# A change to a kernel

A Trainium2 kernel in raw Bass. Each change is traced through the code before it is run; then its result is given, and at the end why.

## The inputs

From the reference program:

~~~python
kernel_name = 'mk_gnn_resnorm_d2_gnn_r8_2e002e'
~~~

The reference program's inputs, by name, type and shape:

~~~text
x: float32 [12500, 64]
src: int32 [200000]
dst: int32 [200000]
edge_attr_64: float32 [200000, 64]
edge_weight1: float32 [200000, 1]
L0_gnn_W: float32 [64, 64]
L0_gnn_b: float32 [64]
L0_gnn_eps: float32 []
L1_gnn_W1: float32 [129, 64]
L1_gnn_b1: float32 [64]
L1_gnn_W2: float32 [64, 64]
L1_gnn_b2: float32 [64]
~~~

## The kernel

This version passes the check below. Parts that the changes do not touch are left out, as marked.

~~~python
from contextlib import ExitStack
import concourse.bass as bass
from concourse import mybir
F32 = mybir.dt.float32
I32 = mybir.dt.int32
U8 = mybir.dt.uint8
ALU = mybir.AluOpType
ACT = mybir.ActivationFunctionType
AX = mybir.AxisListType
P = 128
D = 64
N = 12500
E = 200000
TILES = 8
GROUP = P * TILES
RING = 7
TURNS = -(-E // (GROUP * RING))
GROUPS = TURNS * RING
E_PAD = GROUPS * GROUP
LAST_EDGES = E - (GROUPS - 1) * GROUP
LAST_TILES = -(-LAST_EDGES // P)
WIN = 96
BLK = 7
BANK_ROWS = 4
BATCH = P * BLK
BATCHES = -(-N // BATCH)
N_PAD = BATCHES * BATCH
COLS = N_PAD + WIN
HALF = GROUPS // 2
LN_EPS = 1e-5
# ... lines 31 to 42 stand in the diff
def build(nc, x, xT_in_dram, src, src_row, dst, dst_cols_in, dst_row, ea, ew, W, b, eps, W1, b1, W2, b2, out):
    ctx = ExitStack()
    with ctx:
        def sb(name, shape, dt=F32):
            return ctx.enter_context(nc.sbuf_tensor(name, shape, dt))
        def ps(name, cols):
            return ctx.enter_context(nc.psum_tensor(name, [P, cols], F32))
        def sem(name):
            return ctx.enter_context(nc.semaphore(name))
        def ring_sem(name):
# ... lines 53 to 59 stand in the diff
        lane_i = sb("lane_i", [WIN, 1], I32)
# ... lines 61 to 72 stand in the diff
        low_g = sb("low_g", [HALF, 2])
        high_g = sb("high_g", [HALF, 2])
        diag = sb("diag", [HALF, 4, HALF])
        low_all = sb("low_all", [P, GROUPS])
# ... lines 77 to 82 stand in the diff
        batch_end = sb("batch_end", [P, BATCHES])
        is_final = sb("is_final", [P, TURNS, BATCHES])
        n_final = sb("n_final", [P, TURNS])
        final_i = sb("final_i", [P, TURNS + 1], I32)
        nodes0 = sb("nodes0", [P, COLS])
        sum0 = nodes0[0:D]
# ... lines 89 to 97 stand in the diff
        gat = sb("gat", [P, RING, TILES * D])
        msg = sb("msg", [P, RING, TILES, D + 1])
        hot = sb("hot", [P, RING, TILES, WIN])
        B_win = sb("B_win", [WIN + 1, RING, D])
        hotT = attr[0:WIN + 1, 0:4, :].rearrange("p (w h) (j q) -> p w (h j) q", w=2, q=P)
# ... lines 103 to 109 stand in the diff
        std = sb("std", [P, BLK])
        rstd = sb("rstd", [P, BLK])
        x1_b = sb("x1_b", [P, BLK, D])
        x1T = sb("x1T", [D + 1, BLK, P])
        AB_b = sb("AB_b", [P, 2, BLK, D])
# ... lines 115 to 121 stand in the diff
        rows_in = sem("rows_in")
        xT_in = sem("xT_in")
        pick_src_in = sem("pick_src_in")
        pick_bytes_made = sem("pick_bytes_made")
        pick_bytes_out = sem("pick_bytes_out")
        pick_off_in = sem("pick_off_in")
        dst_in = sem("dst_in")
        ident_made = sem("ident_made")
        zeros_made = sem("zeros_made")
        dve_setup = sem("dve_setup")
        pe_setup = sem("pe_setup")
        sums_cleared = sem("sums_cleared")
        windows_known = sem("windows_known")
        window_moved = sem("window_moved")
        idx_in = ring_sem("idx_in")
        gathered = ring_sem("gathered")
        hot_made = ring_sem("hot_made")
        added = ring_sem("added")
        msg_made = ring_sem("msg_made")
        seg_done = ring_sem("seg_done")
# ... lines 142 to 147 stand in the diff
        far_made = ring_sem("far_made")
        hotT_made = ring_sem("hotT_made")
        B_spread = ring_sem("B_spread")
        picked = ring_sem("picked")
        res_in = sem("res_in")
        hT_made = sem("hT_made")
        proj_done = sem("proj_done")
        y_made = sem("y_made")
        stats_made = sem("stats_made")
        var_made = sem("var_made")
        std_made = sem("std_made")
# ... lines 159 to 171 stand in the diff
        def src_v(t, u):
            return src[bass.ds(edges(t, u), GROUP)].rearrange("(p j) -> p j", p=P)
        def ea_v(t, u):
            return ea[bass.ds(edges(t, u), GROUP), :].rearrange("(p j) d -> p (j d)", p=P)
        def ew_v(t, u):
            return ew[0:1, bass.ds(edges(t, u), GROUP)]
        def dst_row_v(t, u):
# ... lines 179 to 186 stand in the diff
            return sums[:, bass.ds(s * BATCH, BATCH)].rearrange("k (p c) -> k c p", p=P)
# ... lines 188 to 193 stand in the diff
                            min_val=1, max_val=COLS // WIN)
        def window_start(eng, k, t, u):
            low = eng.value_load(low_i[0:1, bass.ds(t * RING + u, 1)], min_val=0, max_val=N_PAD - 1)
            start = start_regs[eng.engine]
            eng.reg_mov(start, low + k * WIN)
# ... lines 199 to 211 stand in the diff
                    for col in cols:
                        eng.lower_ap(col)
                    for e, col in zip(edges_of, cols):
                        ins = copy(turned[:, SLOTS[u], e:e + 1], col)
# ... lines 216 to 222 stand in the diff
            for ring in rings:
                for u in range(RING):
                    eng.sem_inc(ring[u], 1)
        def turn_no(eng, k, t):
            return eng.snap(k * TURNS + t + 1)
        def each_turn(eng, layer, n_pass, body, batch, after_pass=None):
            with eng.Fori(0, n_pass) as k:
                with eng.Fori(0, TURNS) as t:
                    own = turn_no(eng, k, t)
                    m = turn_no(eng, k + n_pass, t) if layer else own
                    body(k, t, m, own)
                    last = k + 1 >= n_pass
                    before = eng.value_load(final_i[0:1, bass.ds(t, 1)], min_val=0, max_val=BATCHES)
                    after = eng.value_load(final_i[0:1, bass.ds(t + 1, 1)], min_val=0, max_val=BATCHES)
                    first = eng.snap(before * last, min_val=0, max_val=BATCHES)
                    end = eng.snap(after * last, min_val=0, max_val=BATCHES)
                    with eng.If(end > first):
                        with eng.Fori(first, end) as s:
                            batch(s, s + layer * BATCHES, m)
                        carry_wait(eng)
# ... lines 243 to 246 left out
        def _(sp):
            def load_groups0(k):
                with sp.Fori(0, TURNS) as t:
                    m = turn_no(sp, k, t)
                    for u in range(RING):
                        sp.wait_ge(added[u], m)
                        sp.dma_start(idx[:, u, :], src_v(t, u)).then_inc(idx_in[u], 16)
                        sp.dma_start(attr[:, u, :], ea_v(t, u)).then_inc(attr_in[u], 16)
            load_groups0(0)
            n_pass = passes(sp)
            with sp.If(n_pass > 1):
# ... lines 258 to 273 stand in the diff
                        sp.dma_start(B_win[0:WIN, u, :], B_dram[bass.ds(start, WIN), :]).then_inc(B_in[u], 16)
                        v, c = last_user(u, own)
                        sp.wait_ge(B_spread[v], c)
                        sp.dma_start(dst_cols(u).rearrange("p j q -> p (j q)"), dst_row_v(t, u)
                                     ).then_inc(dst_spread[u], 16)
                        sp.dma_start(hotT[WIN:WIN + 1, u % 2].rearrange("p j q -> p (j q)"), ew_v(t, u)
                                     ).then_inc(ew_in[u], 16)
        @block.gpsimd
        def _(pool):
            pool.memset(ident[:], 0.0).then_inc(ident_made, 1)
            pool.iota(iota_i[:], pattern=[[1, WIN]], base=0, channel_multiplier=0).then_inc(ident_made, 1)
            pool.iota(lane_i[:], pattern=[[0, 1]], base=0, channel_multiplier=1).then_inc(ident_made, 1)
            pool.wait_ge(ident_made, 3)
            pool.affine_select(out=ident[:], in_=ident[:], compare_op=ALU.not_equal, fill=1.0, base=0,
                               pattern=[[-1, P]], channel_multiplier=1).then_inc(ident_made, 1)
            def gather_group(table, m, u, tiles):
                pool.wait_ge(idx_in[u], m * 16)
                pool.wait_ge(msg_made[u], m)
                carry_wait(pool)
                for j in range(tiles):
                    pool.indirect_dma_start(
# ... lines 295 to 329 stand in the diff
            act.wait_ge(zeros_made, 1)
            act.dma_start(W1AB[D:D + 1, D:2 * D], zeros[0:1, 0:D]).then_inc(weights_in, 16)
            act.dma_start(W2_65[0:D, :], W2).then_inc(weights_in, 16)
            act.dma_start(W2_65[D:D + 1, :], b2).then_inc(weights_in, 16)
            act.dma_start(tables[0][:, 0:N_PAD], xT_in_dram).then_inc(xT_in, 16)
# ... lines 335 to 342 stand in the diff
            for c in range(0, COLS, ZERO_COLS):
                ins = act.activation(sum1[:, c:c + ZERO_COLS], zeros[0:D + 1, :], ACT.Copy)
            ins.then_inc(sums_cleared, 1)
            def relu(m, u):
                act.wait_ge(added[u], m + 1)
                act.wait_ge(seg_done[u], m)
                act.activation(msg[:, u, :, 0:D], gat[:, u, :].rearrange("p (j d) -> p j d", d=D),
                               ACT.Relu).then_inc(msg_made[u], 1)
# ... lines 351 to 356 stand in the diff
                for u in range(RING):
# ... lines 358 to 377 stand in the diff
            each_turn(act, 0, n_pass, turn0, batch0)
            def make_hotT(t, own, u):
                act.wait_ge(dst_spread[u], own * 16)
                act.activation(hotT[0:WIN, u % 2], dst_cols(u), ACT.Abs, bias=node_behind[:, bass.ds(t * RING + u, 1)]
                               ).then_inc(far_made[u], 1)
                act.wait_ge(far_made[u], own)
                act.activation(hotT[0:WIN, u % 2], hotT[0:WIN, u % 2], ACT.Relu, bias=ones[0:WIN, 0:1], scale=-1.0
                               ).then_inc(hotT_made[u], 1)
            def turn1(k, t, m, own):
                make_hotT(t, own, 0)
                for u in range(RING):
                    if u + 1 < RING:
                        make_hotT(t, own, u + 1)
                    relu(m, u)
                    pick_columns(act, copy_column, ACT_PICKED, 1, t, u)
            def window_on(k):
# ... lines 394 to 405 stand in the diff
            first_credit(pe, seg_done, B_spread)
            pe.wait_ge(ident_made, 4)
            pe.wait_ge(dve_setup, 3)
            for h in range(2):
                pe.matmul(sum_ps[h][:, 0:HALF], ones[0:HALF, :], diag[:, h, :], start=True, stop=True)
# ... lines 411 to 417 stand in the diff
                v, c = last_user(u, m)
                pe.wait_ge(sum_kept[v], c)
                for j in range(TILES):
# ... lines 421 to 478 stand in the diff
            pe.wait_ge(edge_row_in, 16 * RING)
            def spread_B(m, own, u):
                pe.wait_ge(hotT_made[u], own)
                pe.wait_ge(ew_in[u], own * 16)
                pe.wait_ge(B_in[u], own * 16)
                v, c = last_user(u, m)
# ... lines 485 to 509 stand in the diff
            dve.memset(sum0[:, 0:COLS // 4], 0.0)
            dve.wait_ge(rows_in, 16)
            dve.tensor_reduce(low_g[:], dst_rows, AX.X, ALU.min)
            dve.tensor_reduce(high_g[:], dst_rows, AX.X, ALU.max).then_inc(dve_setup, 1)
            dve.wait_ge(ident_made, 4)
            dve.wait_ge(dve_setup, 2)
            for h in range(2):
                dve.tensor_scalar(diag[:, h, :], ident[0:HALF, 0:HALF], low_g[:, h:h + 1], None, ALU.mult)
                ins = dve.tensor_scalar(diag[:, 2 + h, :], ident[0:HALF, 0:HALF], high_g[:, h:h + 1], None,
                                        ALU.mult)
            ins.then_inc(dve_setup, 1)
            dve.tensor_scalar(batch_end[:], iota_i[:, 0:BATCHES], 1.0, float(BATCH), ALU.add, ALU.mult)
            dve.tensor_copy(lane[:], lane_i[:])
# ... lines 523 to 529 stand in the diff
                ins = dve.tensor_copy(low_all[:, h * HALF:(h + 1) * HALF], sum_ps[h][:, 0:HALF])
            ins.then_inc(dve_setup, 1)
            dve.wait_ge(dve_setup, 4)
            for h in range(2):
                ins = dve.tensor_tensor(span[:, h * HALF:(h + 1) * HALF], z_ps[h][:, 0:HALF],
                                        low_all[:, h * HALF:(h + 1) * HALF], ALU.subtract)
            dve.tensor_copy(low_i[:], low_all[:])
            dve.tensor_scalar(node_behind[:], low_all[0:WIN, :], lane[:, 0:1], -1.0, ALU.add, ALU.mult)
            dve.tensor_reduce(low_behind[:, 0, 0:TURNS], low_all[:].rearrange("p (t u) -> p t u", u=RING),
                              AX.X, ALU.min).then_inc(dve_setup, 1)
            dve.wait_ge(dve_setup, 5)
            dve.tensor_reduce(span_max[:], span[:], AX.X, ALU.max)
            for n in range(STEPS):
                now, then = n % 2, 1 - n % 2
                dve.tensor_tensor(low_behind[:, then, 0:TURNS], low_behind[:, now, 0:TURNS],
                                  low_behind[:, now, 2 ** n:2 ** n + TURNS], ALU.min).then_inc(dve_setup, 1)
                dve.wait_ge(dve_setup, 6 + n)
            dve.tensor_tensor(is_final[:],
                              low_behind[:, STEPS % 2, 1:TURNS + 1].unsqueeze(2).to_broadcast([P, TURNS, BATCHES]),
                              batch_end[:].unsqueeze(1).to_broadcast([P, TURNS, BATCHES]), ALU.is_ge
                              ).then_inc(dve_setup, 1)
            dve.tensor_copy(span_i[:], span_max[:])
            dve.wait_ge(dve_setup, 6 + STEPS)
            dve.tensor_reduce(n_final[:], is_final[:], AX.X, ALU.add).then_inc(dve_setup, 1)
            dve.wait_ge(pick_src_in, 16 * PICKS)
# ... lines 555 to 568 stand in the diff
                dve.tensor_tensor(
                    hot[:, u],
                    dst_rel[:, bass.ds(t * RING + u, 1), :].rearrange("p g j -> p (g j)").unsqueeze(2)
# ... lines 572 to 589 stand in the diff
                                             op0=ALU.max, op1=ALU.add).then_inc(y_made, 1)
                else:
                    dve.tensor_tensor(y[:], proj, x_b[:], ALU.add).then_inc(y_made, 1)
                dve.wait_ge(y_made, c + 1)
                for r in range(BLK):
                    ins = dve.bn_stats(stats[:, r, :], y[:, r, :])
                ins.then_inc(stats_made, 1)
                dve.wait_ge(stats_made, c + 1)
                carry_wait(dve)
                for r in range(BLK):
                    ins = dve.bn_aggr(mean_var[:, r, :], stats[:, r, :])
                ins.then_inc(var_made, 1)
                dve.wait_ge(std_made, c + 1)
                dve.reciprocal(rstd[:], std[:]).then_inc(rstd_made, 1)
                dve.wait_ge(rstd_made, c + 1)
                dve.wait_ge(stored, stored_before)
                for r in range(BLK):
# ... lines 607 to 645 stand in the diff
            def move_nodes(k):
# ... lines 647 to 674 stand in the diff
           L1_gnn_W2, L1_gnn_b2):
    import numpy as np
    import concourse.bacc as bacc
    from concourse.bass_utils import run_bass_kernel_spmd
    def padded(a, rows, value=0):
        a = np.ascontiguousarray(a)
        return np.concatenate([a, np.full((rows - a.shape[0],) + a.shape[1:], value, a.dtype)])
    def edges_padded(a, value=0):
        a = padded(a, E_PAD, value)
        last = a[-GROUP:].reshape(TILES, P, *a.shape[1:])
        a[-GROUP:] = last.swapaxes(0, 1).reshape(GROUP, *a.shape[1:])
# ... lines 686 to 697 stand in the diff
        "dst_row": edge_rows(dst, N),
        "ea": edges_padded(edge_attr_64),
        "ew": edge_rows(edge_weight1),
        "W": np.ascontiguousarray(L0_gnn_W),
        "b": row(L0_gnn_b),
        "eps": row(L0_gnn_eps),
        "W1": np.ascontiguousarray(L1_gnn_W1),
        "b1": row(L1_gnn_b1),
        "W2": np.ascontiguousarray(L1_gnn_W2),
        "b2": row(L1_gnn_b2),
    }
    arrays = {f"in_{name}": a for name, a in arrays.items()}
# ... lines 710 to 716 left out
~~~

## The check

Each version is built for the chip and then run in the instruction-level simulator with its race detector on. The run must end, and the outputs must be finite and agree with the reference within bounds. A version can fail by a data race, a semaphore race, a deadlock, NaN or inf, wrong values, a read of memory that it has not written, or a refusal by the build. The simulator fills memory that was never written with NaN and refuses most reads of bytes that still belong to an earlier tile.

## Change 1, to the kernel above

~~~diff
--- before.py
+++ after.py
@@ -31,12 +31,16 @@
 ZERO_COLS = 790
 STEPS = 5
 CHUNK = 16
-ACT_PICKED = {5: (0, 0, 1, 1, 2, 2, 3, 4)}
-PICKED = ACT_PICKED
-SLOTS = {u: i for i, u in enumerate(PICKED)}
-PICKS = len(PICKED)
-assert all(v < u and len(steps) * CHUNK == P for u, steps in PICKED.items() for v in steps)
-assert PICKS * TURNS <= P and COLS >= PICKS * TURNS * P
+IDX_BEHIND = 4
+VEC_PICKED = ({3: (0, 0, 0, 1, 1, 1, 2, 2), 6: (2, 3, 3, 3, 4, 4, 5, 5)},
+              {3: (0, 0, 0, 1, 1, 1, 2, 2), 6: (2, 3, 3, 3, 4, 4, 5, 5)})
+ACT_PICKED = ({},
+              {})
+PICKED = tuple({**vec, **act} for vec, act in zip(VEC_PICKED, ACT_PICKED))
+SLOTS = {u: i for i, u in enumerate(sorted({*PICKED[0], *PICKED[1]}))}
+PICKS = len(SLOTS)
+assert all(v < u and len(steps) * CHUNK == P for picks in PICKED for u, steps in picks.items() for v in steps)
+assert WIN + PICKS <= P and COLS >= TURNS * P
 assert HALF <= P and N < N_PAD and COLS % ZERO_COLS == 0 and TURNS < 2 ** STEPS and BATCHES <= WIN
 def last_user(u, m):
     return (u - 2, m + 1) if u >= 2 else (RING - 1 - (RING - 1 - u) % 2, m)
@@ -53,7 +57,7 @@
             return [sem(f"{name}{u}") for u in range(RING)]
         A_dram = nc.dram_tensor("A_dram", (N_PAD, D), F32).ap()
         B_dram = nc.dram_tensor("B_dram", (COLS, D), F32).ap()
-        pick_dram = nc.dram_tensor("pick_dram", (PICKS * TURNS, P), I32).ap()
+        pick_dram = nc.dram_tensor("pick_dram", (TURNS, PICKS, P), I32).ap()
         x1_dram = nc.dram_tensor("x1_dram", (N_PAD, D), F32).ap()
         ident = sb("ident", [P, P])
         iota_i = sb("iota_i", [P, WIN], I32)
@@ -61,12 +65,13 @@
         lane = sb("lane", [WIN, 1])
         ones = sb("ones", [P, P])
         zeros = sb("zeros", [P, ZERO_COLS])
-        W_in = sb("W_in", [D, D])
-        WT65 = sb("WT65", [D + 1, D])
+        W_in = sb("W_in", [D, 2, D])
+        W_sum_x = sb("W_sum_x", [2 * D, D])
+        b_in = sb("b_in", [1, BLK, D])
         W1AB = sb("W1AB", [D + 1, 2 * D])
         W2_65 = sb("W2_65", [D + 1, D])
-        eps_in = sb("eps_in", [D, 1])
-        one_eps = sb("one_eps", [D, 1])
+        eps_in = sb("eps_in", [2 * D, 1])
+        one_eps = sb("one_eps", [2 * D, 1])
         ln_eps = sb("ln_eps", [P, 1])
         dst_i = sb("dst_i", [P, GROUPS, TILES], I32)
         dst_rel = sb("dst_rel", [P, GROUPS, TILES])
@@ -77,6 +82,7 @@
         span = sb("span", [P, GROUPS])
         span_max = sb("span_max", [P, 1])
         low_i = sb("low_i", [P, GROUPS], I32)
+        start_off = sb("start_off", [1, TURNS, RING + 1], I32)
         node_behind = sb("node_behind", [WIN, GROUPS])
         span_i = sb("span_i", [P, 1], I32)
         low_behind = sb("low_behind", [P, 2, TURNS + 2 ** (STEPS - 1)])
@@ -89,9 +95,9 @@
         tables = (nodes0[D:2 * D], nodes0[0:D])
         nodes1 = sb("nodes1", [P, COLS])
         sum1 = nodes1[0:D + 1]
-        pick_off = nodes1[WIN:WIN + 1, :].bitcast(I32)
-        pick_src = sb("pick_src", [PICKS * TURNS, P], I32)
-        pick_bytes = sb("pick_bytes", [PICKS * TURNS, P], I32)
+        pick_off = nodes1[WIN:WIN + PICKS, 0:TURNS * P].bitcast(I32)
+        pick_src = sb("pick_src", [TURNS, PICKS, P], I32)
+        pick_bytes = sb("pick_bytes", [TURNS, PICKS, P], I32)
         turned = sb("turned", [D, PICKS, P])
         idx = sb("idx", [P, RING, TILES], I32)
         attr = sb("attr", [P, RING, TILES * D])
@@ -103,7 +109,7 @@
         dst_rows = hot.ap().rearrange("p u j q -> p (u j q)")[0:HALF, 0:2 * GROUP].rearrange(
             "p (h e) -> p h e", h=2).bitcast(I32)
         x_b = sb("x_b", [P, BLK, D])
-        hT = sb("hT", [D + 1, BLK, P])
+        hT = sb("hT", [2 * D, BLK, P])
         y = sb("y", [P, BLK, D])
         stats = sb("stats", [P, BLK, 6])
         mean_var = sb("mean_var", [P, BLK, 2])
@@ -115,7 +121,7 @@
         sum_ps = [ps(f"sum_ps{w}", 512) for w in range(2)]
         z_ps = [ps(f"z_ps{w}", 512) for w in range(2)]
         wide_ps = [ps(f"wide_ps{w}", 1024) for w in range(2)]
-        window = wide_ps[1][:, BATCH:BATCH + WIN]
+        window = wide_ps[1][:, 512:512 + WIN]
         waits_carried = sem("waits_carried")
         weights_in = sem("weights_in")
         edge_row_in = sem("edge_row_in")
@@ -142,6 +148,7 @@
         sum_kept = ring_sem("sum_kept")
         attr_in = ring_sem("attr_in")
         attr_up = ring_sem("attr_up")
+        picked_up = ring_sem("picked_up")
         ew_in = ring_sem("ew_in")
         B_in = ring_sem("B_in")
         dst_spread = ring_sem("dst_spread")
@@ -159,13 +166,12 @@
         rstd_made = sem("rstd_made")
         norm_made = sem("norm_made")
         stored = sem("stored")
-        x_turned = sem("x_turned")
         x1_turned = sem("x1_turned")
         x1T_made = sem("x1T_made")
         AB_done = sem("AB_done")
-        AB_low_copied = sem("AB_low_copied")
-        AB_high_copied = sem("AB_high_copied")
-        AT_done = sem("AT_done")
+        AB_copied = sem("AB_copied")
+        AT_low_done = sem("AT_low_done")
+        AT_high_done = sem("AT_high_done")
         AT_kept = sem("AT_kept")
         def edges(t, u):
             return (t * RING + u) * GROUP
@@ -179,8 +185,8 @@
             return dst_row[0:1, bass.ds(edges(t, u), GROUP)].to_broadcast([WIN, GROUP])
         def dst_cols(u):
             return hotT[0:WIN, u % 2].bitcast(I32)
-        def tiles_gathered(u):
-            return TILES - 1 if u in PICKED else TILES
+        def tiles_gathered(layer, u):
+            return TILES - 1 if u in PICKED[layer] else TILES
         def batch_v(dram, s):
             return dram[bass.ds(s * BATCH, BATCH), :].rearrange("(p c) d -> p c d", p=P)
         def cols_v(sums, s):
@@ -188,6 +194,7 @@
         def AB_part(first, end):
             return (wide_ps[0][:, first * 2 * D:end * 2 * D].rearrange("p (r a d) -> p r a d", a=2, d=D),
                     AB_b[:, :, first:end, :].rearrange("p a r d -> p r a d"))
+        AT_parts = ((wide_ps[1], 0, BANK_ROWS), (wide_ps[0], BANK_ROWS, BLK))
         def passes(eng):
             eng.wait_ge(windows_known, 1)
             return eng.snap(eng.value_load(span_i[0:1, 0:1], min_val=0, max_val=N_PAD - 1) // WIN + 1,
@@ -199,13 +206,13 @@
             eng.reg_alu(start, start, N_PAD, op=ALU.min)
             return eng.snap(start, min_val=0, max_val=N_PAD)
         def pick_columns(eng, copy, picked_here, layer, t, step):
-            for u, steps in picked_here.items():
+            for u, steps in picked_here[layer].items():
                 for c, at in enumerate(steps):
                     if at != step:
                         continue
                     edges_of = range(c * CHUNK, (c + 1) * CHUNK)
                     places = [eng.alloc_register(f"place{layer}_{u}_{e}") for e in edges_of]
-                    eng.load(places, pick_off[:, bass.ds(t * P + (SLOTS[u] * TURNS * P + c * CHUNK), CHUNK)])
+                    eng.load(places, pick_off[SLOTS[u]:SLOTS[u] + 1, bass.ds(t * P + c * CHUNK, CHUNK)])
                     cols = [tables[layer].bitcast(U8)[
                         :, bass.ds(eng.snap(place, donate=True, min_val=0, max_val=4 * (N - 1), out_of_modulus=4), 4)
                     ].bitcast(F32) for place in places]
@@ -216,7 +223,7 @@
                     if c + 1 == len(steps):
                         ins.then_inc(picked[u], 1)
         ALL_STORED = 16 * (1 + 3 * BATCHES)
-        start_regs = {eng.engine: eng.alloc_register("window_start") for eng in (nc.sync, nc.vector)}
+        start_regs = {nc.sync.engine: nc.sync.alloc_register("window_start")}
         def carry_wait(eng):
             eng.sem_inc(waits_carried, 1)
         def first_credit(eng, *rings):
@@ -258,16 +265,21 @@
                 with sp.Fori(1, n_pass) as k:
                     load_groups0(k)
                 carry_wait(sp)
-            for u in range(RING):
-                sp.wait_ge(added[u], n_pass * TURNS + 1)
-            carry_wait(sp)
+            def load_idx(t, u, m):
+                sp.wait_ge(added[u], m)
+                sp.dma_start(idx[:, u, :], src_v(t, u)).then_inc(idx_in[u], 16)
+            for v in range(RING - IDX_BEHIND):
+                load_idx(0, v, n_pass * TURNS + 1)
             with sp.Fori(0, n_pass) as k:
                 with sp.Fori(0, TURNS) as t:
                     own = turn_no(sp, k, t)
                     m = turn_no(sp, k + n_pass, t)
                     for u in range(RING):
-                        sp.wait_ge(added[u], m)
-                        sp.dma_start(idx[:, u, :], src_v(t, u)).then_inc(idx_in[u], 16)
+                        v = (u - IDX_BEHIND) % RING
+                        if u < IDX_BEHIND:
+                            load_idx(t, v, m)
+                        else:
+                            load_idx(t + 1, v, m + 1)
                         start = window_start(sp, k, t, u)
                         sp.wait_ge(stored, ALL_STORED)
                         sp.wait_ge(B_spread[u], own)
@@ -295,35 +307,38 @@
                         out=gat[:, u, j * D:(j + 1) * D], out_offset=None, in_=table[:, :],
                         in_offset=bass.IndirectOffsetOnAxis(ap=idx[:, u, j:j + 1], axis=0),
                     ).then_inc(gathered[u], 16 if j + 1 < tiles else 16 * (TILES + 1 - tiles))
-            def gather_pass(table, k):
+            def gather_pass(layer, k):
+                table = A_dram if layer else x
                 with pool.Fori(0, TURNS - 1) as t:
                     for u in range(RING):
-                        gather_group(table, turn_no(pool, k, t), u, tiles_gathered(u))
+                        gather_group(table, turn_no(pool, k, t), u, tiles_gathered(layer, u))
                 m = turn_no(pool, k, TURNS - 1)
                 for u in range(RING - 1):
-                    gather_group(table, m, u, tiles_gathered(u))
+                    gather_group(table, m, u, tiles_gathered(layer, u))
                 gather_group(table, m, RING - 1, LAST_TILES)
-            gather_pass(x, 0)
+            gather_pass(0, 0)
             n_pass = passes(pool)
             with pool.If(n_pass > 1):
                 with pool.Fori(1, n_pass) as k:
-                    gather_pass(x, k)
+                    gather_pass(0, k)
                 carry_wait(pool)
             pool.wait_ge(stored, ALL_STORED)
             with pool.Fori(0, n_pass) as k:
-                gather_pass(A_dram, k + n_pass)
+                gather_pass(1, k + n_pass)
         @block.scalar
         def _(act):
             first_credit(act, msg_made)
+            act.sem_inc(AT_kept, 1)
+            next_batch = act.alloc_register("next_batch")
             act.dma_start(dst_rows, dst.rearrange("(h p e) -> p h e", h=2, p=HALF)).then_inc(rows_in, 16)
             act.dma_start(dst_i[:], dst_cols_in).then_inc(dst_in, 16)
             for u, i in SLOTS.items():
-                act.dma_start(pick_src[i * TURNS:(i + 1) * TURNS, :],
+                act.dma_start(pick_src[:, i, :],
                               src_row.rearrange("o (t u j p) -> (o t) u j p", u=RING, j=TILES, p=P)[:, u, TILES - 1, :]
                               ).then_inc(pick_src_in, 16)
-            act.dma_start(eps_in[:], eps.to_broadcast([D, 1])).then_inc(weights_in, 16)
-            act.dma_start(W_in[:], W).then_inc(weights_in, 16)
-            act.dma_start(WT65[D:D + 1, :], b).then_inc(weights_in, 16)
+            act.dma_start(eps_in[D:2 * D], eps.to_broadcast([D, 1])).then_inc(weights_in, 16)
+            act.dma_start(W_in[:], W.unsqueeze(1).to_broadcast([D, 2, D])).then_inc(weights_in, 16)
+            act.dma_start(b_in[:], b.unsqueeze(1).to_broadcast([1, BLK, D])).then_inc(weights_in, 16)
             act.dma_start(W1AB[0:D, 0:D], W1[0:D, :]).then_inc(weights_in, 16)
             act.dma_start(W1AB[0:D, D:2 * D], W1[D:2 * D, :]).then_inc(weights_in, 16)
             act.dma_start(W1AB[D:D + 1, 0:D], b1).then_inc(weights_in, 16)
@@ -335,8 +350,9 @@
             act.wait_ge(pick_bytes_made, 1)
             act.dma_start(pick_dram, pick_bytes[:]).then_inc(pick_bytes_out, 16)
             act.wait_ge(pick_bytes_out, 16)
-            act.dma_start(pick_off[:, 0:PICKS * TURNS * P], pick_dram.rearrange("r e -> (r e)").unsqueeze(0)
+            act.dma_start(pick_off.rearrange("i (t e) -> i t e", t=TURNS), pick_dram.rearrange("t i e -> i t e")
                           ).then_inc(pick_off_in, 16)
+            act.dma_start(x_b[:], batch_v(x, 0)).then_inc(res_in, 16)
             for u in range(RING):
                 act.dma_start(B_win[WIN:WIN + 1, u, :], W1[2 * D:2 * D + 1, :]).then_inc(edge_row_in, 16)
             act.dma_start(B_dram[N_PAD:COLS, :], zeros[0:WIN, 0:D]).then_inc(stored, 16)
@@ -351,6 +367,11 @@
             def root(c):
                 act.wait_ge(var_made, c + 1)
                 act.activation(std[:], mean_var[:, :, 1], ACT.Sqrt, bias=ln_eps[:, 0:1]).then_inc(std_made, 1)
+            def load_next_batch(dram, s):
+                act.reg_mov(next_batch, s + 1)
+                act.reg_alu(next_batch, next_batch, BATCHES - 1, op=ALU.min)
+                act.dma_start(x_b[:], batch_v(dram, act.snap(next_batch, min_val=0, max_val=BATCHES - 1))
+                              ).then_inc(res_in, 16)
             def copy_column(out, col):
                 return act.activation(out, col, ACT.Copy)
             def turn0(k, t, m, own):
@@ -358,20 +379,25 @@
                     relu(m, u)
                     pick_columns(act, copy_column, ACT_PICKED, 0, t, u)
             def batch0(s, c, m):
-                act.dma_start(x_b[:], batch_v(x, s)).then_inc(res_in, 16)
                 root(c)
                 act.wait_ge(norm_made, c + 1)
                 act.dma_start(batch_v(x1_dram, s), x1_b[:]).then_inc(stored, 16)
                 act.wait_ge(x1_turned, s + 1)
-                act.activation(x1T[0:D], wide_ps[1][0:D, 0:BATCH].rearrange("k (c p) -> k c p", p=P),
+                act.activation(x1T[0:D], wide_ps[0][0:D, 0:BATCH].rearrange("k (c p) -> k c p", p=P),
                                ACT.Copy).then_inc(x1T_made, 1)
+                load_next_batch(x, s)
                 act.wait_ge(AB_done, s + 1)
-                AB_ps, AB_rows = AB_part(0, BANK_ROWS)
-                act.activation(AB_rows, AB_ps, ACT.Copy).then_inc(AB_low_copied, 1)
-                act.wait_ge(AB_low_copied, s + 1)
-                act.wait_ge(AB_high_copied, s + 1)
+                AB_ps, AB_rows = AB_part(0, BLK)
+                act.activation(AB_rows, AB_ps, ACT.Copy).then_inc(AB_copied, 1)
+                act.wait_ge(AB_copied, s + 1)
                 act.dma_start(batch_v(A_dram, s), AB_b[:, 0]).then_inc(stored, 16)
                 act.dma_start(batch_v(B_dram, s), AB_b[:, 1]).then_inc(stored, 16)
+                for (AT_ps, first, end), done in zip(AT_parts, (AT_low_done, AT_high_done)):
+                    act.wait_ge(done, s + 1)
+                    carry_wait(act)
+                    ins = act.activation(cols_v(tables[1], s)[:, first:end, :],
+                                         AT_ps[0:D, 0:(end - first) * P].rearrange("k (c p) -> k c p", p=P), ACT.Copy)
+                ins.then_inc(AT_kept, 1)
             act.wait_ge(xT_in, 16)
             act.wait_ge(pick_off_in, 16)
             n_pass = passes(act)
@@ -394,12 +420,16 @@
                 act.wait_ge(window_moved, n_pass + k + 2)
                 carry_wait(act)
             def batch1(s, c, m):
-                act.dma_start(x_b[:], batch_v(x1_dram, s)).then_inc(res_in, 16)
                 root(c)
                 act.wait_ge(norm_made, c + 1)
                 act.dma_start(batch_v(out, s), x1_b[:]).then_inc(stored, 16)
-            act.wait_ge(AT_kept, BATCHES)
+                load_next_batch(x1_dram, s)
+            act.wait_ge(AT_kept, BATCHES + 1)
+            act.wait_ge(stored, ALL_STORED)
+            act.wait_ge(res_in, 16 * (BATCHES + 1))
+            act.dma_start(x_b[:], batch_v(x1_dram, 0)).then_inc(res_in, 16)
             each_turn(act, 1, n_pass, turn1, batch1, window_on)
+            act.wait_ge(res_in, 16 * 2 * (BATCHES + 1))
             act.wait_ge(stored, ALL_STORED + 16 * BATCHES)
         @block.tensor
         def _(pe):
@@ -411,7 +441,8 @@
                 mm = pe.matmul(z_ps[h][:, 0:HALF], ones[0:HALF, :], diag[:, 2 + h, :], start=True, stop=True)
             mm.then_inc(pe_setup, 1)
             pe.wait_ge(weights_in, 16 * 9)
-            pe.transpose(wide_ps[0][0:D, 0:D], W_in[:], ident[0:D, 0:D]).then_inc(pe_setup, 1)
+            pe.transpose(wide_ps[0][:, 0:D], W_in[:].rearrange("o a k -> o (a k)"), ident[0:D, 0:D]
+                         ).then_inc(pe_setup, 1)
             def segment_sums(m, u, rows):
                 pe.wait_ge(msg_made[u], m + 1)
                 pe.wait_ge(hot_made[u], m + 1)
@@ -421,58 +452,58 @@
                     mm = pe.matmul(sum_ps[u % 2][0:rows, 0:WIN], msg[:, u, j, 0:rows], hot[:, u, j, :],
                                    start=(j == 0), stop=(j == TILES - 1))
                 mm.then_inc(seg_done[u], 1)
-            def project(c, weights):
+            def project(layer, c):
+                rows, weights = ((2 * D, W_sum_x), (D + 1, W2_65))[layer]
                 pe.wait_ge(hT_made, c + 1)
+                carry_wait(pe)
+                if layer == 0:
+                    pe.matmul(z_ps[0][:, 0:BLK * D], ones[0:1, :], b_in[:].rearrange("o r d -> o (r d)"),
+                              start=True, stop=False)
                 for r in range(BLK):
-                    mm = pe.matmul(z_ps[0][:, r * D:(r + 1) * D], hT[:, r, :], weights[:], start=True, stop=True)
+                    mm = pe.matmul(z_ps[0][:, r * D:(r + 1) * D], hT[0:rows, r, :], weights[:],
+                                   start=layer == 1, stop=layer == 1 or r == BLK - 1)
                 mm.then_inc(proj_done, 1)
             def lift_attr(m, u):
                 pe.wait_ge(attr_in[u], m * 16)
                 v, c = last_user(u, m)
                 pe.wait_ge(added[v], c)
-                gathered_cols = tiles_gathered(u) * D
+                gathered_cols = tiles_gathered(0, u) * D
                 mm = pe.matmul(z_ps[u % 2][:, 0:gathered_cols], ident[:], attr[:, u, 0:gathered_cols],
                                start=True, stop=True)
-                if u in PICKED:
-                    pe.matmul(z_ps[u % 2][:, gathered_cols:], ident[:], attr[:, u, gathered_cols:],
-                              start=True, stop=False)
-                else:
-                    mm.then_inc(attr_up[u], 1)
-            def lift_picked(m, u, lifted):
+                if u in PICKED[0]:
+                    mm = pe.matmul(z_ps[u % 2][:, gathered_cols:], ident[:], attr[:, u, gathered_cols:],
+                                   start=True, stop=False)
+                mm.then_inc(attr_up[u], 1)
+            def lift_picked(m, u):
                 pe.wait_ge(picked[u], m)
                 pe.matmul(z_ps[u % 2][:, (TILES - 1) * D:TILES * D], turned[:, SLOTS[u], :], ident[0:D, 0:D],
-                          start=False, stop=True).then_inc(lifted[u], 1)
+                          start=False, stop=True).then_inc(picked_up[u], 1)
             def turn0(k, t, m, own):
                 lift_attr(m, 0)
                 for u in range(RING):
                     if u + 1 < RING:
                         lift_attr(m, u + 1)
                     segment_sums(m, u, D)
-                    if u + 1 in PICKED:
-                        lift_picked(m, u + 1, attr_up)
+                    if u + 1 in PICKED[0]:
+                        lift_picked(m, u + 1)
             def batch0(s, c, m):
-                pe.wait_ge(res_in, s * 16 + 16)
-                carry_wait(pe)
-                for r in range(BLK):
-                    mm = pe.transpose(wide_ps[0][0:D, r * P:(r + 1) * P], x_b[:, r, :], ident[:])
-                mm.then_inc(x_turned, 1)
-                project(c, WT65)
+                project(0, c)
                 pe.wait_ge(norm_made, c + 1)
                 carry_wait(pe)
                 for r in range(BLK):
-                    mm = pe.transpose(wide_ps[1][0:D, r * P:(r + 1) * P], x1_b[:, r, :], ident[:])
+                    mm = pe.transpose(wide_ps[0][0:D, r * P:(r + 1) * P], x1_b[:, r, :], ident[:])
                 mm.then_inc(x1_turned, 1)
                 pe.wait_ge(x1T_made, s + 1)
                 for r in range(BLK):
                     mm = pe.matmul(wide_ps[0][:, r * P:(r + 1) * P], x1T[:, r, :], W1AB[:], start=True, stop=True)
                 mm.then_inc(AB_done, 1)
-                for first, end in ((0, BANK_ROWS), (BANK_ROWS, BLK)):
-                    mm = pe.matmul(wide_ps[1][0:D, first * P:end * P], W1AB[:, 0:D], x1T[:, first:end, :],
-                                   start=True, stop=True)
-                mm.then_inc(AT_done, 1)
-                pe.wait_ge(AB_low_copied, s + 1)
-                pe.wait_ge(AB_high_copied, s + 1)
-                carry_wait(pe)
+                for (AT_ps, first, end), done in zip(AT_parts, (AT_low_done, AT_high_done)):
+                    pe.wait_ge(AT_kept, s + 1)
+                    if first:
+                        pe.wait_ge(AB_copied, s + 1)
+                    carry_wait(pe)
+                    pe.matmul(AT_ps[0:D, 0:(end - first) * P], W1AB[:, 0:D], x1T[:, first:end, :],
+                              start=True, stop=True).then_inc(done, 1)
             pe.wait_ge(windows_known, 1)
             n_pass = passes(pe)
             each_turn(pe, 0, n_pass, turn0, batch0)
@@ -485,25 +516,30 @@
                 pe.wait_ge(added[v], c)
                 for j in range(TILES):
                     mm = pe.matmul(z_ps[u % 2][:, j * D:(j + 1) * D], hotT[:, u % 2, j, :], B_win[:, u, :],
-                                   start=True, stop=j < tiles_gathered(u))
-                if u not in PICKED:
-                    mm.then_inc(B_spread[u], 1)
+                                   start=True, stop=j < tiles_gathered(1, u))
+                mm.then_inc(B_spread[u], 1)
             def turn1(k, t, m, own):
                 for u in range(RING):
                     spread_B(m, own, u)
                     if u >= 1:
                         segment_sums(m, u - 1, D + 1)
-                    if u in PICKED:
-                        lift_picked(m, u, B_spread)
+                    if u in PICKED[1]:
+                        lift_picked(m, u)
                 segment_sums(m, RING - 1, D + 1)
             def batch1(s, c, m):
-                project(c, W2_65)
+                project(1, c)
                 pe.wait_ge(y_made, c + 1)
                 carry_wait(pe)
             each_turn(pe, 1, n_pass, turn1, batch1)
         @block.vector
         def _(dve):
             first_credit(dve, hot_made, added, sum_kept)
+            def first_starts():
+                dve.tensor_scalar(start_off[:, :, 0:RING], low_all[0:1, :].rearrange("p (t u) -> p t u", u=RING),
+                                  4.0, None, ALU.mult)
+            def next_starts():
+                dve.tensor_scalar(start_off[:, :, 0:RING], start_off[:, :, 0:RING], 4.0 * WIN, 4.0 * N_PAD,
+                                  ALU.add, ALU.min)
             dve.memset(zeros[:], 0.0).then_inc(zeros_made, 1)
             dve.memset(ln_eps[:], LN_EPS)
             dve.memset(ones[:], 1.0).then_inc(dve_setup, 1)
@@ -523,7 +559,7 @@
             dve.memset(low_behind[:], float(N_PAD))
             dve.memset(final_i[:], 0)
             dve.memset(msg[:, :, :, D:D + 1], 1.0)
-            dve.memset(hT[D:D + 1], 1.0)
+            dve.memset(one_eps[:], 1.0)
             dve.memset(x1T[D:D + 1], 1.0)
             dve.wait_ge(pe_setup, 1)
             for h in range(2):
@@ -555,14 +591,16 @@
             dve.tensor_scalar(pick_bytes[:], pick_src[:], 4.0, None, ALU.mult).then_inc(pick_bytes_made, 1)
             dve.memset(sum0[:, COLS // 4:COLS], 0.0)
             dve.wait_ge(weights_in, 16 * 9)
-            dve.tensor_scalar(one_eps[:], eps_in[:], 1.0, None, ALU.add)
+            dve.tensor_scalar(one_eps[D:2 * D], eps_in[D:2 * D], 1.0, None, ALU.add).then_inc(dve_setup, 1)
             dve.wait_ge(pe_setup, 2)
-            dve.tensor_copy(WT65[0:D, :], wide_ps[0][0:D, 0:D])
+            dve.wait_ge(dve_setup, 8 + STEPS)
+            dve.tensor_scalar(W_sum_x[:], wide_ps[0][:, 0:D], one_eps[:, 0:1], None, ALU.mult)
             dve.wait_ge(dst_in, 16)
             dve.tensor_tensor(dst_rel[:], dst_i[:], low_all[:].unsqueeze(2).to_broadcast([P, GROUPS, TILES]),
                               ALU.subtract)
+            first_starts()
             dve.tensor_copy(window, iota_i[:]).then_inc(dve_setup, 1)
-            dve.wait_ge(dve_setup, 8 + STEPS)
+            dve.wait_ge(dve_setup, 9 + STEPS)
             dve.tensor_copy(final_i[:, 1:TURNS + 1], n_final[:]).then_inc(windows_known, 1)
             def make_hot(t, m, u):
                 dve.wait_ge(seg_done[u], m)
@@ -572,18 +610,24 @@
                     .to_broadcast([P, TILES, WIN]),
                     window.unsqueeze(1).to_broadcast([P, TILES, WIN]), ALU.is_equal,
                 ).then_inc(hot_made[u], 1)
-            def keep_sums(k, t, m, u, rows, sums):
-                start = window_start(dve, k, t, u)
+            def windows_of(layer, t):
+                starts = [dve.alloc_register(f"start{layer}_{u}") for u in range(RING)]
+                dve.load(starts, start_off[:, bass.ds(t, 1), 0:RING].rearrange("o t u -> o (t u)"))
+                return [(sum0, sum1)[layer].bitcast(U8)[
+                    :, bass.ds(dve.snap(start, donate=True, min_val=0, max_val=4 * N_PAD, out_of_modulus=4), 4 * WIN)
+                ].bitcast(F32) for start in starts]
+            def keep_sums(m, u, cols):
                 dve.wait_ge(seg_done[u], m + 1)
                 if u == 0:
                     dve.wait_ge(sum_kept[RING - 1], m)
                 else:
                     dve.wait_ge(sum_kept[u - 1], m + 1)
-                cols = sums[0:rows, bass.ds(start, WIN)]
-                dve.tensor_tensor(cols, sum_ps[u % 2][0:rows, 0:WIN], cols, ALU.add).then_inc(sum_kept[u], 1)
+                carry_wait(dve)
+                dve.tensor_tensor(cols[u], sum_ps[u % 2][0:cols[u].shape[0], 0:WIN], cols[u], ALU.add
+                                  ).then_inc(sum_kept[u], 1)
             def residual_and_norm(layer, c, stored_before):
                 dve.wait_ge(proj_done, c + 1)
-                dve.wait_ge(res_in, c * 16 + 16)
+                dve.wait_ge(res_in, (c + layer + 1) * 16)
                 proj = z_ps[0][:, 0:BLK * D].rearrange("p (c d) -> p c d", d=D)
                 if layer == 0:
                     dve.scalar_tensor_tensor(out=y[:], in0=proj, scalar=0.0, in1=x_b[:],
@@ -607,39 +651,34 @@
                     ins = dve.tensor_scalar(x1_b[:, r, :], y[:, r, :], mean_var[:, r, 0:1],
                                             rstd[:, r:r + 1], ALU.subtract, ALU.mult)
                 ins.then_inc(norm_made, 1)
-            def add_up(u):
-                gathered_cols = tiles_gathered(u) * D
+            def add_up(layer, u, own):
+                gathered_cols = tiles_gathered(layer, u) * D
                 ins = dve.tensor_tensor(gat[:, u, 0:gathered_cols], z_ps[u % 2][:, 0:gathered_cols],
                                         gat[:, u, 0:gathered_cols], ALU.add)
-                if u in PICKED:
+                if u in PICKED[layer]:
+                    dve.wait_ge(picked_up[u], own)
                     ins = dve.tensor_copy(gat[:, u, gathered_cols:], z_ps[u % 2][:, gathered_cols:])
                 ins.then_inc(added[u], 1)
             def turn0(k, t, m, own):
+                cols = windows_of(0, t)
                 make_hot(t, m, 0)
                 for u in range(RING):
+                    pick_columns(dve, dve.tensor_copy, VEC_PICKED, 0, t, u)
                     dve.wait_ge(gathered[u], m * (16 * TILES))
                     dve.wait_ge(attr_up[u], m)
-                    add_up(u)
+                    add_up(0, u, m)
                     if u + 1 < RING:
                         make_hot(t, m, u + 1)
                     if u >= 1:
-                        keep_sums(k, t, m, u - 1, D, sum0)
-                keep_sums(k, t, m, RING - 1, D, sum0)
+                        keep_sums(m, u - 1, cols)
+                keep_sums(m, RING - 1, cols)
             def batch0(s, c, m):
-                dve.wait_ge(x_turned, s + 1)
                 dve.wait_ge(sum_kept[RING - 1], m + 1)
-                dve.scalar_tensor_tensor(out=hT[0:D], in0=wide_ps[0][0:D, 0:BATCH].rearrange("k (c p) -> k c p", p=P),
-                                         scalar=one_eps[:, 0:1], in1=cols_v(sum0, s),
-                                         op0=ALU.mult, op1=ALU.add).then_inc(hT_made, 1)
+                carry_wait(dve)
+                dve.tensor_copy(hT[:], cols_v(nodes0, s)).then_inc(hT_made, 1)
                 residual_and_norm(0, c, s * 48 + 16)
-                dve.wait_ge(AB_done, s + 1)
-                AB_ps, AB_rows = AB_part(BANK_ROWS, BLK)
-                dve.tensor_copy(AB_rows, AB_ps).then_inc(AB_high_copied, 1)
-                dve.wait_ge(AT_done, s + 1)
-                carry_wait(dve)
-                dve.tensor_copy(cols_v(tables[1], s), wide_ps[1][0:D, 0:BATCH].rearrange("k (c p) -> k c p", p=P)
-                                ).then_inc(AT_kept, 1)
             def move_window(before, k):
+                next_starts()
                 dve.tensor_scalar(window, window, float(WIN), None, ALU.add).then_inc(window_moved, 1)
                 dve.wait_ge(window_moved, before + k + 1)
                 carry_wait(dve)
@@ -647,28 +686,33 @@
                 dve.tensor_scalar(node_behind[:], node_behind[:], float(WIN), None, ALU.subtract)
                 move_window(n_pass + 1, k)
             n_pass = passes(dve)
+            dve.wait_ge(xT_in, 16)
+            dve.wait_ge(pick_off_in, 16)
             each_turn(dve, 0, n_pass, turn0, batch0, lambda k: move_window(0, k))
+            first_starts()
             dve.tensor_copy(window, iota_i[:]).then_inc(window_moved, 1)
             dve.wait_ge(window_moved, n_pass + 1)
             carry_wait(dve)
             dve.wait_ge(sums_cleared, 1)
-            def add_spread(m, own, u):
-                dve.wait_ge(gathered[u], m * (16 * TILES))
-                dve.wait_ge(B_spread[u], own + 1)
-                add_up(u)
+            dve.wait_ge(AT_kept, BATCHES + 1)
             def turn1(k, t, m, own):
+                cols = windows_of(1, t)
                 make_hot(t, m, 0)
                 for u in range(RING):
                     if u + 1 < RING:
                         make_hot(t, m, u + 1)
-                    add_spread(m, own, u)
+                    pick_columns(dve, dve.tensor_copy, VEC_PICKED, 1, t, u)
+                    dve.wait_ge(gathered[u], m * (16 * TILES))
+                    dve.wait_ge(B_spread[u], own + 1)
+                    add_up(1, u, m)
                     if u >= 1:
-                        keep_sums(k, t, m, u - 1, D + 1, sum1)
-                keep_sums(k, t, m, RING - 1, D + 1, sum1)
+                        keep_sums(m, u - 1, cols)
+                keep_sums(m, RING - 1, cols)
             def batch1(s, c, m):
                 dve.wait_ge(sum_kept[RING - 1], m + 1)
                 dve.wait_ge(proj_done, c)
-                dve.tensor_copy(hT[:], cols_v(sum1, s)).then_inc(hT_made, 1)
+                carry_wait(dve)
+                dve.tensor_copy(hT[0:D + 1], cols_v(sum1, s)).then_inc(hT_made, 1)
                 residual_and_norm(1, c, s * 16 + ALL_STORED)
             each_turn(dve, 1, n_pass, turn1, batch1, move_nodes)
 def kernel(x, src, dst, edge_attr_64, edge_weight1, L0_gnn_W, L0_gnn_b, L0_gnn_eps, L1_gnn_W1, L1_gnn_b1,
@@ -686,12 +730,14 @@
         return a
     def edge_rows(a, value=0):
         return np.ascontiguousarray(edges_padded(a, value).reshape(GROUPS, P, TILES).swapaxes(1, 2)).reshape(1, E_PAD)
+    def turn_behind(a):
+        return np.concatenate([a, a[:RING * GROUP]])
     def row(a):
         return np.ascontiguousarray(a).reshape(1, -1)
     arrays = {
         "x": padded(x, N_PAD),
         "xT": np.ascontiguousarray(padded(x, N_PAD).T),
-        "src": edges_padded(src),
+        "src": turn_behind(edges_padded(src)),
         "src_row": edge_rows(src),
         "dst": edges_padded(dst, N),
         "dst_cols": np.ascontiguousarray(edges_padded(dst, N).reshape(GROUPS, P, TILES).swapaxes(0, 1)),
~~~

### Trace

1. Hunks in order.
- Constants: picks move from ACT group 5 to VEC groups 3 and 6. SLOTS={3:0, 6:1}, PICKS=2.
- Buffers: `pick_dram`, `pick_src`, `pick_bytes` become [28,2,128]. `pick_off` is on `nodes1` partitions 96 and 97. `W_in`, `eps_in`, `one_eps` and `hT` are reshaped; `W_sum_x` and `b_in` are new. `start_off` is new.
- PSUM: `window` moves to `wide_ps[1]` column 512.
- Semaphores: `picked_up`, `AB_copied`, `AT_low_done`, `AT_high_done` are added; `x_turned`, `AT_done` and the AB halves go.
- SP: idx loads run four groups ahead, and the `added` barrier is dropped.
- ACT: x_b is prefetched, and ACT copies all of AB and AT.
- PE: bias matmul; `attr_up` and `B_spread` are raised before the picked lift; AT parts are in two tensors.
- DVE: windows come from `start_off`, picks run on DVE, add_up waits `picked_up`, and hT is one copy.
- Host: `src` gets one more turn.

2. Sizes. TURNS=28, GROUPS=196, BATCH=896, BATCHES=14, N_PAD=12544, COLS=12640. The last window starts at byte 50176, plus 384 gives 50560 = 4*COLS, so it is in bounds. `min(start+384, 50176)` repeated gives the same clip as before.

3. Is `dve_setup` still counted right? The increments are ones 1, high_g 2, diag 3, low_all 4, low_behind 5, steps to 10, is_final 11, n_final 12, one_eps 13, window 14. The waits `8 + STEPS`=13 and `9 + STEPS`=14 agree. `weights_in` still has nine DMAs.

4. Layer 0 projection. The W transpose takes [64,128] to [128,64], with W^T twice. `one_eps` is 1 on rows 0..63 from the memset and 1+eps on 64..127. hT holds sum over x^T, written before by `xT_in`, which DVE waits for. The product is W(sum+(1+eps)x). The bias matmul with start=True covers 448 columns, sets their bits, and seven start=False matmuls add to them. The values hold. `hT[D]` in layer 1 comes from row D of sum1, so the removed memset is not missed.

5. SP idx. Before the loop v=0,1,2 load turn 0. At u=0..3, v=3..6 load turn t; at u=4..6, v=0..2 load t+1 with m+1. At t=27 turn 28 is read, which is the appended copy of turn 0, right for a next pass. The last wait is `added[v]` ≥ 2*n_pass*28+1, reached with the credit. hotT over attr: the removed barrier is replaced by `sp.wait_ge(stored, ALL_STORED)`, which follows all layer 0 turns.

6. x_b. One load precedes the batches, then one after each `norm_made`. Batch 0 waits 16. After 14 batches the count is 240 = 16*(BATCHES+1). The x1 load gives 256, and c=14, layer 1 waits (14+1+1)*16=256. The last wait is 480 = 16*30. It balances.

7. Batch PSUM. x1 transposes go to `wide_ps[0]`, ACT copies them, AB overwrites, ACT copies. AT low goes to bank 0 of `wide_ps[1]`, AT high to bank 0 of `wide_ps[0]` after `AB_copied`. First `AT_kept` wait is 1, met by the credit; s=13 waits 14, met. The window sits alone in bank 1 of `wide_ps[1]`, so DVE's next `make_hot` cannot meet PE there. Next batch's transpose into `wide_ps[0]` waits `norm_made`, which needs `std_made` from ACT after its AT copies. ACT's writes to sum0 columns of batch s lie below later windows, by is_final.

8. x1_b: DVE no longer waits AB_done. Its next write waits `std_made` for the next batch, issued by ACT after `AB_done` of this one. hT, x1T and AB_b are likewise ordered.

9. Picked groups, layer 0. Do DVE and PE meet in a bank of z_ps? For u=3 `lift_attr` writes `z_ps[1][:, 0:448]`, then 448:512 with stop=False, and raises `attr_up[3]`. PE then does segment_sums(2), then `lift_picked`: `pe.wait_ge(picked[u], m)` and a write of `z_ps[1][:, 448:512]`.
DVE finishes the picks of group 3 at step 2 (the last step entries are 2, 2), before `added[2]`. At u=3 it waits `gathered[3]` and `attr_up[3]`, and `add_up` reads `z_ps[u % 2][:, 0:gathered_cols]`. Only after that read is issued comes `dve.wait_ge(picked_up[u], own)`.

10. Does some wait order them? PE's lift needs picked[3] and, through segment_sums(2), msg_made[2], hot_made[2] and sum_kept[0]; none of them waits for DVE's read of group 3. DVE's read needs attr_up[3], from before the lift. Neither waits for the other. Columns 0:448 and 448:512 are disjoint bytes, but z_ps[1] is 512 fp32, one 2 KiB bank, and both touch all four quadrants. The Trainium skill's PSUM page says two engines on one bank and quadrant collide even at disjoint columns, and that the guard must be by bank. In the old code `lifted[u]` was attr_up itself, so the DVE read waited for the lift.

11. Group 6 repeats it on z_ps[0]: its last pick is at step 5, and the lift follows segment_sums(5). In layer 1, `mm.then_inc(B_spread[u], 1)` fires before segment_sums(u-1) and the lift, while DVE's read waits only B_spread and gathered. It is the same hole on every turn.

12. Are the values hurt otherwise? The lift finds bits set on 448:512 and adds; `picked_up` guards the tensor_copy and reuse of `turned`. Counts m from 1 match for picked and picked_up. No deadlock: picks need no gather of their own group.

13. Register loads: DVE reads `start_off` after window_moved or windows_known waits that follow its writes. `pick_off` slot 1 is read at partition 97; no printed rule forbids a register load there. DVE holds seven starts and sixteen places; the limit is not printed.

14. Weighing: setup, prefetch, batch PSUM and counts close. The open fault is PE's `lift_picked` write against DVE's first tensor_tensor in `add_up`, same bank and quadrants, unordered from the first turn at group 3. The forecast is a data race by PSUM bank. The remaining doubt is whether the detector judges by bank or by bytes; with bytes alone the version would likely pass.

Verdict before the run: it fails with a data race (chance of passing: 36 in 100).

### Result

The version was refused by the build.

~~~text
AssertionError: ran out of SBUF while allocating tensor AB_b (dt.float32[128, 2, 7, 64]); need 3584B, have 384B (base=228960, top=229344)
  line 760, in kernel: build(nc, *args, out)
  line 120, in build: AB_b = sb("AB_b", [P, 2, BLK, D])
  line 51, in sb: return ctx.enter_context(nc.sbuf_tensor(name, shape, dt))
~~~

## Trying a fix

The build stops at `AB_b`, the last SBUF tensor: it needs 3584 B per partition and 229344 - 228960 = 384 B are left, so 3200 B are missing. A tensor takes its row bytes on every partition. The change adds `b_in` (1792), `start_off` (28*8*4 = 896), 256 in `W_in`, and 512 each in `pick_src`, `pick_bytes` and `turned`: 4480 B, where 1280 were free. A repair must return at least 3200 B without overlapping live data. `b_in` serves only layer 0, and row 0 of `B_win` has its exact shape, as `RING` equals `BLK`, and is first written in layer 1. `pick_src` and `pick_bytes` (1024 B each) are finished in setup, before `AB_b` is first written, and fit its two 1792 B halves. These overlays return 3840 B. `start_off` and `turned` hold data that both layers use.

~~~diff
--- before.py
+++ after.py
@@ -68,5 +68,4 @@
         W_in = sb("W_in", [D, 2, D])
         W_sum_x = sb("W_sum_x", [2 * D, D])
-        b_in = sb("b_in", [1, BLK, D])
         W1AB = sb("W1AB", [D + 1, 2 * D])
         W2_65 = sb("W2_65", [D + 1, D])
@@ -97,6 +96,4 @@
         sum1 = nodes1[0:D + 1]
         pick_off = nodes1[WIN:WIN + PICKS, 0:TURNS * P].bitcast(I32)
-        pick_src = sb("pick_src", [TURNS, PICKS, P], I32)
-        pick_bytes = sb("pick_bytes", [TURNS, PICKS, P], I32)
         turned = sb("turned", [D, PICKS, P])
         idx = sb("idx", [P, RING, TILES], I32)
@@ -106,4 +103,5 @@
         hot = sb("hot", [P, RING, TILES, WIN])
         B_win = sb("B_win", [WIN + 1, RING, D])
+        b_in = B_win[0:1, 0:BLK, :]
         hotT = attr[0:WIN + 1, 0:4, :].rearrange("p (w h) (j q) -> p w (h j) q", w=2, q=P)
         dst_rows = hot.ap().rearrange("p u j q -> p (u j q)")[0:HALF, 0:2 * GROUP].rearrange(
@@ -119,4 +117,7 @@
         x1T = sb("x1T", [D + 1, BLK, P])
         AB_b = sb("AB_b", [P, 2, BLK, D])
+        pick_src, pick_bytes = (
+            AB_b[0:TURNS, a].rearrange("t r d -> t (r d)")[:, 0:PICKS * P].rearrange(
+                "t (i e) -> t i e", i=PICKS).bitcast(I32) for a in range(2))
         sum_ps = [ps(f"sum_ps{w}", 512) for w in range(2)]
         z_ps = [ps(f"z_ps{w}", 512) for w in range(2)]
~~~

The overlays free 3840 B against 3200 missing, so `AB_b` fits with 640 B over. ACT waits for `pick_bytes_made` and `pick_bytes_out` before it writes `AB_b`; SP waits for `ALL_STORED`, behind the last bias matmul, before it fills `B_win`. Both reuses are ordered. The main risk is what the build stop hid: steps 9 to 11's shared bank of `z_ps`, if the detector judges by bank, or a refused register load. That keeps the chance moderate. Chance of passing: 60 in 100.

The patched version failed with a data race.

~~~text
PsumBankConflict: PSUM bank conflict (core 0): DVE READ(z_ps1) and the earlier PE WRITE(z_ps1) both use PSUM bank 3, partitions 0-31, and nothing orders them: the earlier instruction is PE instruction #35 and engine DVE is only synchronized with PE instructions through #26. Two engines may not access one 2048-byte PSUM bank within the same 32-partition quadrant at the same time, reads included and whether or not their bytes overlap (here partitions 0-127 on PE and 0-127 on DVE): the bank is one single-ported RAM per partition and the hardware does not arbitrate. On trn2 the NEFF runs to completion and NRT reports TRAINIUM_NC_ERROR_TYPE_PSUM_COLLISION (NRT_EXEC_COMPLETED_WITH_ERR, code 1004), a colliding read can return corrupted data and a colliding Activation or DVE write is mostly dropped; measured for every pairing of a PE write, an Activation read or write and a DVE read or write in one block, clean across quadrants and across banks. Order the two with a semaphore wait, or put them on different banks. (neuron-cc's scheduler fences such pairs, in a pass concourse does not run; Til
~~~

### A second try, on top of the first

The first cause was right and its patch holds: the build passes, and the PSUM fault that it hid, found in steps 9 to 11, now shows. PE #35 in the message is the `lift_picked` of group 3: five setup instructions, then `lift_attr` and `segment_sums` up to group 3's two lift matmuls, #25 and #26, eight matmuls of `segment_sums(m, 2, D)`, and the lift. DVE is synchronized through #26, which carries `attr_up[3]`, and reads `z_ps[1]`; its wait for `picked_up` comes only after that first `tensor_tensor`. The change moved `attr_up` and `B_spread` ahead of the lift. A repair must order DVE's first read of a picked group and the lift, or put them on different banks; here the read can wait for the lift. Raising the wait inside `add_up` does so for groups 3 and 6 in both layers, and leaves the early `B_spread` that frees `hotT` and `B_win`.

~~~diff
--- before.py
+++ after.py
@@ -655,8 +655,9 @@
             def add_up(layer, u, own):
                 gathered_cols = tiles_gathered(layer, u) * D
+                if u in PICKED[layer]:
+                    dve.wait_ge(picked_up[u], own)
                 ins = dve.tensor_tensor(gat[:, u, 0:gathered_cols], z_ps[u % 2][:, 0:gathered_cols],
                                         gat[:, u, 0:gathered_cols], ALU.add)
                 if u in PICKED[layer]:
-                    dve.wait_ge(picked_up[u], own)
                     ins = dve.tensor_copy(gat[:, u, gathered_cols:], z_ps[u % 2][:, gathered_cols:])
                 ins.then_inc(added[u], 1)
~~~

Both DVE reads now follow the lift, and the next write to the bank still waits for `added`. No cycle arises: before the lift PE needs `msg_made` and `hot_made` of group u - 1, `sum_kept` of group u - 3 and `picked[u]`, and none of them waits for what DVE does once it enters `add_up` for u. The message shows that setup and the first register loads ran. What remains is a later hidden fault in the batches or in layer 1, whose counts balanced in the trace. Chance of passing: 85 in 100.

The patched version passed the check.

The run confirms both cures in the simulator's check; the patched version was not run on a chip. The moved wait cures the bank fault without surplus order: DVE's first read of groups 3 and 6 now follows the lift. It gives up the overlap of that read with `segment_sums(u - 1)`. PE could instead raise `attr_up` and `B_spread` after the lift, as before the change, but `hotT` and `B_win` would then be released later.

## Why change 1 failed

First fault: SBUF has to hold all its tensors at once, and one on few partitions reserves its bytes on all 128. The Trainium skill's SBUF page gives about 208 KiB (212992 B) as usable. Before the change the shapes simply left room.

Second fault: by the Trainium skill's PSUM page, two engines may not use one bank and quadrant at once, even on disjoint columns. Before the change, `attr_up` and `B_spread` of a picked group rose with the lift itself.

On a chip. The build refuses this version, so no program exists and nothing reaches a chip.

The trace in hindsight. Step 2, headed "Sizes", counted turns and window bytes but never SBUF. Step 1 listed the reshaped and new buffers without bytes, so it was assumed that they fit. Step 1 also said that the idx loads run four groups ahead. They run three ahead: `RING - IDX_BEHIND` is 3, and at u=0 the load is for group 3, as step 5 has it. That slip bore on neither fault.

Every `sb(...)` shape is printed. Their per-partition bytes up to `x1T` sum to 212056. With `AB_b` the sum is 215640, already above 212992 before padding. `nodes0` and `nodes1` alone take 101120 B, a sign that space was tight.

Steps 9 to 11 named the second fault, and the first try's run confirmed it on group 3 once the build passed. It also settled the doubt of step 14: the detector judges by bank. Step 14 ranked this fault first although a build refusal comes before any run.

To carry over. When a change adds or widens SBUF buffers, sum the bytes per partition of all buffers that are allocated at once, counting one-partition tensors in full, and compare with about 208 KiB. When a change raises a semaphore ahead of a later PSUM write, check that every access by another engine to the same bank and quadrant is still ordered against that write.
